# A change to a kernel

A Trainium2 kernel in raw Bass. Each change is traced through the code before it is run; then its result is given, and at the end why.

## The inputs

From the reference program:

~~~python
kernel_name = 'mk_vit_tower_d1_tok_img2048_r4_a6f3b7'
~~~

The reference program's inputs, by name, type and shape:

~~~text
x: float32 [16, 192, 64, 2]
L0_tok_log_dt: float32 [192]
L0_tok_B_ri: float32 [192, 64, 2]
L0_tok_inv_A_real: float32 [192, 64]
L0_tok_A_imag: float32 [192, 64]
L0_attn_weight_qkv: float32 [3072, 512]
L0_attn_weight_proj: float32 [512, 2048]
L0_ffn_router_weight: float32 [64, 512]
L0_ffn_router_bias: float32 [64]
L0_ffn_expert_bias: float32 [64, 512]
~~~

## The kernel

This version passes the check below. Parts that the changes do not touch are left out, as marked.

~~~python
from contextlib import ExitStack
import numpy as np
import concourse.bass as bass
from concourse import mybir
F32 = mybir.dt.float32
F16 = mybir.dt.float16
I32 = mybir.dt.int32
ALU = mybir.AluOpType
ACT = mybir.ActivationFunctionType
AX_X = mybir.AxisListType.X
RMAX = bass.bass_isa.ReduceOp.max
P = 128
BATCH, SEQ, MODES = 16, 192, 64
HID = 512
NKV, QPG, D = 4, 4, 128
NH = NKV * QPG
GROUP = QPG + 2
KT = HID // P
PAIRS = BATCH // 2
PT = 2 * SEQ
TT = PT // P
S0, S1 = P, SEQ - P
EXPERTS, TOP_K = 64, 8
EPS = 1e-5
NK_, NA, NJ = 16, HID // P, 8
NKA = NK_ + NA
NTAB = NKA + NJ
TAB_H = 32
CH = 8
CPG, NCH = TAB_H // CH, SEQ // CH
STORE_H = 16
BANK_H = 4
HHALF = SEQ // 2
X_SCALE = 2.0 ** 10
W_SCALE = 2.0 ** 14
QKV_STORE = 2.0 ** 9
P_SCALE = 2.0 ** 14
QKV_EVAC = QKV_STORE / (X_SCALE * W_SCALE)
OUT_EVAC = 1.0 / P_SCALE
NORM_FLOOR = 2.0 ** -60
MASKED = -1e30
ROUND = 1.5 * 2.0 ** 23
TWO_PI = 6.283185
# ... lines 44 to 47 left out
C_L = C_M1 + SEQ
C_OFF = C_L + NTAB
C_HALF = C_OFF + NTAB
C_ONE = C_HALF + 3
NCONST = C_ONE + 1
# ... lines 53 to 65 left out
RING = 5
def padded(g, prev, nxt):
    return prev and nxt and g < NKV - 1
# ... lines 69 to 89 left out
def body_tasks(prev, nxt):
    return [t for g in range(NKV) for t in slot_tasks(g, prev, nxt)]
TASKS = {
# ... lines 93 to 98 left out
SEGMENTS = list(TASKS)
ON_SCALAR = ("A", "V", "T", "D", "XX")
INDEX = {seg: {t: i for i, t in enumerate(ts)} for seg, ts in TASKS.items()}
SCALAR_INDEX = {seg: {t: i for i, t in enumerate([t for t in ts if t[0] in ON_SCALAR])} for seg, ts in TASKS.items()}
class Where:
    def __init__(self, seg, p):
        self.seg, self.p = seg, p
        self.prev = seg in ("mid", "last")
        self.next = seg in ("first", "mid")
class Signal:
    def __init__(self, sem, lead=0, first=0, mid=0, last=0, tail=0):
        self.sem = sem
        self.n = dict(lead=lead, first=first, mid=mid, last=last, tail=tail)
    def at(self, w, k):
        n, i = self.n, SEGMENTS.index(w.seg)
        before = sum(n[s] * (PAIRS - 2 if s == "mid" else 1) for s in SEGMENTS[:i])
        if w.seg != "mid":
            return before + k
        return w.p * n["mid"] + (before - n["mid"] + k)
def count(f):
    return {seg: f(seg) for seg in SEGMENTS}
def await_(eng, signal, w, k):
    v = signal.at(w, k)
    if not (isinstance(v, int) and v <= 0):
        eng.wait_ge(signal.sem, v)
def await_apart(eng, signal, w, k, spare):
    await_(eng, signal, w, k)
    if not isinstance(w.p, int):
        eng.sem_inc(spare, 1)
def vit_tower(nc, x, log_dt, b_ri, inv_a_real, a_imag, w_qkv, w_proj, r_weight, r_bias, e_bias, const, out):
    with ExitStack() as ctx:
        def sb(name, shape, dt=F32, c=ctx):
            return c.enter_context(nc.sbuf_tensor(name, shape, dt))
        def sem(name):
            return ctx.enter_context(nc.semaphore(name))
        h_dram = nc.dram_tensor("h_tokens", (BATCH * SEQ, HID), F32, kind="Internal").ap()
        out_rows = out.rearrange("c s l -> (c s) l")
        bank = [ctx.enter_context(nc.psum_tensor(f"bank{i}", [P, 512], F32)) for i in range(8)]
# ... lines 137 to 148 left out
        alpha, beta = wsc[:, 8:9], wsc[:, 10:11]
        one = ExitStack()
        G = sb("G", [P, 2, BATCH, SEQ], c=one)
        ht = sb("ht", [P, 2, STORE_H, P], c=one)
        x_a = ht[0:HHALF, :, :, :].rearrange("p i h b -> p (i h b)").rearrange("p (c s d m) -> p c s d m", c=BATCH // 2, s=2, d=2)
        phase_t = sb("phase_t", [P, TAB_H, NTAB], c=one)
        decay_t = sb("decay_t", [P, TAB_H, NTAB], c=one)
        sin_t = sb("sin_t", [P, 2, TAB_H, NTAB], c=one)
        cos_t = sb("cos_t", [P, 2, TAB_H, NTAB], c=one)
        pf_i = sb("pf_i", [P, 2, TAB_H, NA], c=one)
        pg = sb("pg", [P, 4, TAB_H, NA], c=one)
        ur = sb("ur", [P, SEQ], c=one)
        re = sb("re", [P, SEQ], c=one)
        fr = sb("fr", [P, SEQ], c=one)
        fi = sb("fi", [P, SEQ], c=one)
        junk = sb("junk", [P, 1024], F16, c=one)
        r_in = sb("r_in", [EXPERTS, HID], c=one)
        par = ExitStack()
        x_b = sb("x_b", [HHALF, BATCH // 2, 2, 2, 2 * MODES], c=par)
        par_in = sb("par_in", [HHALF, 2, 2, 2, MODES], c=par)
        b_in = sb("b_in", [HHALF, 2, 2, 2 * MODES], c=par)
        el = sb("el", [P, 2, SEQ], c=par)
        ev = sb("ev", [P, 4, 2, SEQ], c=par)
        pw = sb("pw", [P, 15, SEQ], c=par)
        bw = sb("bw", [P, 8, SEQ], c=par)
        par.close()
        QA = sb("QA", [P, 2, CH, NJ, NK_], c=one)
        QB = sb("QB", [P, 2, CH, NJ, NK_], c=one)
        CP = sb("CP", [P, 2, CH, NA, BATCH], c=one)
        CB = sb("CB", [P, 2, CH, NA, BATCH], c=one)
        one.close()
        results, weights = bank[0:3], bank[3:5]
        cos_j = bank[5][:, :].rearrange("p (i h j) -> p i h j", i=2, h=TAB_H)
        pf_r = bank[6][:, 0:2 * TAB_H * NA].rearrange("p (i h a) -> p i h a", i=2, h=TAB_H)
        CA = bank[7][:, :].rearrange("p (h a c) -> p h a c", h=CH, a=NA)
        H = sb("H", [P, TT, HID])
# ... lines 185 to 192 left out
        V = sb("V", [P, 2, TT, NKV * D], F16)
# ... lines 194 to 217 left out
        exps_made, norm_in, a_inverse, b_over_a, exp_less_one = (
            sem(s) for s in ("exps_made", "norm_in", "a_inverse", "b_over_a", "exp_less_one"))
        b_made = sem("b_made")
        decay_arg, decay, phase = sem("decay_arg"), sem("decay"), sem("phase")
        sines, cosines, sin_made, cos_made = (sem(s) for s in ("sines", "cosines", "sin_made", "cos_made"))
        cb_made, qb_made, cp_made = sem("cb_made"), sem("qb_made"), sem("cp_made")
# ... lines 224 to 253 left out
        LEAD, FIRST, LAST, TAIL = Where("lead", 0), Where("first", 0), Where("last", PAIRS - 1), Where("tail", PAIRS)
        def banks_of(w, g, b2, r2):
            return 1 + (b2 == 1 and r2 == 1 and padded(g, w.prev, w.next))
        def bodies(eng, lead, body, tail):
            lead(LEAD)
            body(FIRST)
            with eng.Fori(1, PAIRS - 1) as p:
                body(Where("mid", p))
            body(LAST)
            tail(TAIL)
        NG = NCH // CPG
        GT = 2 + BATCH
        W_TASKS = [("q", j) for j in range(NKV * GROUP)] + [("p", j, e) for j in range(KT) for e in range(0, NH, 4)]
        SQ_EACH, ROOTS = 3, 7
        NORM_MAX = ROOTS + 1
        W_FROM, W_EACH = ROOTS + 2, 3
        ARGS, SINES, SQUARED, POWERS = 0, 1, 2, 3
        BEHIND = 1
        def w_tasks(c):
            n = len(W_TASKS)
            return range(min(n, max(0, c - W_FROM) * W_EACH), min(n, max(0, c + 1 - W_FROM) * W_EACH))
        def head_pieces(part, j):
            if j < QPG:
                first = qT[:, part, :, j * S0:(j + 1) * S0]
                rest = qT[:, part, :, QPG * S0 + j * S1:QPG * S0 + (j + 1) * S1]
            else:
                first, rest = kT[:, part, :, 0:S0], kT[:, part, :, S0:SEQ]
            return [(first, lambda b: b[:, 0:2 * S0].rearrange("p (b s) -> p b s", b=2)),
                    (rest, lambda b: b[:, 2 * S0:PT].rearrange("p (b s) -> p b s", b=2))]
        def token_pieces(part, j):
            def piece(at, start, n):
                return (xT[:, part, :, at:at + n], lambda b: b[:, :].rearrange("p (k s) -> p k s", k=KT)[:, :, start:start + n])
            if j == 0:
                return [piece(0, 0, P)]
            if j == 1:
                return [piece(2 * S0, 0, S1), piece(S0, S1, P - S1)]
            return [piece(S0 + P - S1, 0, S1), piece(2 * S0 + S1, S1, S1)]
        def probs_out(part, i):
            if i < 2:
                return PT0[:, part, i, :, 0:S0]
            if i == 2:
                return PT0[:, part].rearrange("p b h s -> p (b h) s")[:, :, S0:SEQ]
            return PT1[:, part, :, :]
        def probs_in(b, i):
            if i < 2:
                return b[:, :].rearrange("p (h s) -> p h s", h=QPG)
            if i == 2:
                return b[:, :].rearrange("p (h s) -> p h s", h=2 * QPG)
            return b[:, 0:2 * P].rearrange("p (h s) -> p h s", h=QPG)
        def in_table(c):
            return c // CPG % 2, slice(CH * (c % CPG), CH * (c % CPG + 1))
        def j_of(t):
            return t.unsqueeze(3).broadcast_to([P, CH, NJ, NK_])
        def k_of(t):
            return t.unsqueeze(2).broadcast_to([P, CH, NJ, NK_])
        def g_of(r, c):
            return G[:, r, :, CH * c:CH * (c + 1)].rearrange("p c h -> p h c").unsqueeze(2).broadcast_to([P, CH, NA, BATCH])
        def a_of(t):
            return t.unsqueeze(3).broadcast_to([P, CH, NA, BATCH])
        def by_channel(v, g, n):
            return v[:, TAB_H * g:TAB_H * (g + 1)].unsqueeze(2).broadcast_to([P, TAB_H, n])
        def by_column(c0):
            return cst[:, c0:c0 + NTAB].unsqueeze(1).broadcast_to([P, TAB_H, NTAB])
        @block.sync
# ... lines 318 to 341 left out
            def load_h(w, q):
                sp.dma_start(H[:, :, :], h_dram[bass.ds(q * PT, PT), :].rearrange("(t p) l -> p t l", p=P)).then_inc(h_in.sem, 16)
            def lead(w):
                for i in range(2):
                    sp.wait_ge(ht_stored[i], 16 * NA * (SEQ // STORE_H // 2))
                load_h(w, 0)
            def body(w):
                if w.next:
                    await_(sp, xn_ready, w, 0)
                    load_h(w, w.p + 1)
                if w.prev:
                    await_(sp, acc_free, w, TT)
                sp.dma_start(Hr[:, :, :], h_dram[bass.ds(w.p * PT, PT), :].rearrange("(t p) l -> p t l", p=P)).then_inc(hr_in.sem, 16)
                if w.prev:
                    store_out(w, w.p - 1)
            def store_out(w, q):
                await_(sp, out_ready, w, 1)
                sp.dma_start(out_rows[bass.ds(q * PT, PT), :].rearrange("(t p) l -> p t l", p=P),
                             z[:, :, :]).then_inc(out_stored.sem, 16)
            def tail(w):
                store_out(w, PAIRS - 1)
                await_(sp, out_stored, w, 16)
            bodies(sp, lead, body, tail)
        @block.tensor
        def _(pe):
            pe.wait_ge(const_in, 16)
            na, nb = [0], [0]
            def bank_a():
                if na[0] >= len(results):
                    pe.wait_ge(a_free, na[0] - len(results) + 1)
                na[0] += 1
                return results[(na[0] - 1) % len(results)]
            def bank_b():
                if nb[0] >= len(weights):
                    pe.wait_ge(b_free, nb[0] - len(weights) + 1)
                nb[0] += 1
                return weights[(nb[0] - 1) % len(weights)]
# ... lines 379 to 431 left out
            def take(w, task):
                i = INDEX[w.seg][task]
                await_(pe, free, w, i + 1 - RING)
                return ring_bank[(ring_start(w) + i) % RING]
            def ready(w, task):
                await_(pe, free, w, INDEX[w.seg][task] + 1)
            def split_product(b, pairs_, rhs_of, lhs_of, last=True):
                n = len(pairs_)
                for i, t in enumerate(pairs_):
                    for c, (l, r) in enumerate(((0, 0), (0, 1), (1, 0))):
                        mm = pe.matmul(b, lhs_of(t, l), rhs_of(t, r), start=(i == 0 and c == 0),
                                       stop=(last and i == n - 1 and c == 2))
                return mm
            def xx(w):
                for j in range(TT):
                    await_(pe, xn_ready, w, j + 1)
                    b = take(w, ("XX", j))
                    for k in range(KT):
                        mm = pe.transpose(b[:, k * P:(k + 1) * P], xn[:, j, k * P:(k + 1) * P], ident)
                    mm.then_inc(full.sem, 1)
            def project(w, u, x_task):
                if x_task is not None:
                    ready(*x_task)
                for j in range(QPG + 1):
                    b = take(w, ("A", u, j))
                    row = GROUP * (u % NKV) + j
                    split_product(b[:, 0:PT], range(KT), lambda t, r: xT[:, r, t, :],
                                  lambda t, l: wq[:, row, l, t, :]).then_inc(full.sem, 1)
            def values(w):
                for t in range(TT):
                    b = take(w, ("V", t))
                    split_product(b[:, :], range(KT), lambda k, r: wq[:, QPG + 1::GROUP, r, k, :],
                                  lambda k, l: xT[:, l, k, t * P:(t + 1) * P]).then_inc(full.sem, 1)
# ... lines 465 to 495 left out
            def turn_z(w):
                for j in range(TT):
                    await_(pe, z_ready, w, j + 1)
                    b = take(w, ("Z", j))
                    for k in range(KT):
                        mm = pe.transpose(b[:, k * P:(k + 1) * P], z[:, j, k * P:(k + 1) * P], ident)
                    mm.then_inc(full.sem, 1)
            def logits(w):
                ready(w, ("Z", TT - 1))
                b = take(w, ("LG",))
                for j in range(TT):
                    for k in range(KT):
                        mm = pe.matmul(b[:, j * EXPERTS:(j + 1) * EXPERTS], zT[:, j, k, :], rwT[:, k, :],
                                       start=(k == 0), stop=(k == KT - 1))
                mm.then_inc(full.sem, 1)
            def turn_weights(w):
                b = take(w, ("WT",))
                await_apart(pe, w_ready, w, 1, pe_passed)
                for j in range(TT):
                    mm = pe.transpose(b[0:EXPERTS, j * P:(j + 1) * P], lg[:, 0, j, :], ident)
                mm.then_inc(full.sem, 1)
            def experts(w):
                ready(w, ("WT",))
                for j in range(TT):
                    b = take(w, ("EB", j))
                    pe.matmul(b[:, :], wT[:, j, :], eb[:, :], start=True, stop=True).then_inc(full.sem, 1)
            def lead(w):
                xx(w)
                project(w, 0, (w, ("XX", TT - 1)))
            def body(w):
                for g in range(NKV):
                    if g == 0:
                        if w.seg == "first":
                            await_(pe, free, LEAD, INDEX["lead"][("A", 0, QPG)] + 1)
                        elif w.seg == "mid":
                            await_(pe, free, w, INDEX["mid"][("A", NKV, QPG)] + 1 - len(TASKS["mid"]))
                        else:
                            await_(pe, free, w, INDEX["mid"][("A", NKV, QPG)] + 1 - len(TASKS["mid"]))
                    else:
                        ready(w, ("A", g, QPG))
# ... lines 536 to 540 left out
                    if g == 0 and w.prev:
                        await_(pe, free, w, INDEX["mid"][("D", NKV - 1, 1, 1)] + 1 - len(TASKS["mid"]))
                    if g > 0 or w.prev:
                        output_group(w, (g - 1) % NKV, (0, 1) if g > 0 else (0,))
# ... lines 545 to 572 left out
            def output_group(w, g, tiles):
                if g < NKV - 1:
                    ready(w, ("D", g, 1, 1))
                for j in tiles:
                    if g == 0 and w.prev:
                        await_(pe, acc_free, w, j + 1)
                    for h in range(QPG):
                        for c, (l, r) in enumerate(((0, 0), (0, 1), (1, 0))):
                            mm = pe.matmul(acc[j][:, :], oT[:, l, h, j * P:(j + 1) * P], wp[:, :, g * QPG + h, r, :],
                                           start=(g == 0 and h == 0 and c == 0), stop=(g == NKV - 1 and h == QPG - 1 and c == 2))
                    if g == NKV - 1:
                        mm.then_inc(acc_full.sem, 1)
            def tail(w):
                await_(pe, free, LAST, INDEX["last"][("D", NKV - 1, 1, 1)] + 1)
                output_group(w, NKV - 1, range(TT))
                turn_z(w)
                logits(w)
                turn_weights(w)
                experts(w)
            bodies(pe, lead, body, tail)
        @block.scalar
        def _(act):
            na = [0]
            def bank_a():
                na[0] += 1
                act.wait_ge(a_full, na[0])
                return results[(na[0] - 1) % len(results)]
            def cp(out_, in_):
                return act.activation(out_, in_, ACT.Copy)
            b = bank_a()
            cp(pw[:, 0, :], b[:, 0:SEQ])
            cp(el[:, 1, :], b[:, SEQ:2 * SEQ]).then_inc(a_free, 1)
            b = bank_a()
            cp(pw[:, 1:3, :], b[:, 0:2 * SEQ].rearrange("p (k h) -> p k h", k=2)).then_inc(a_free, 1)
            def moduli(g):
                act.wait_ge(decay_arg, g + 1)
                act.activation(decay_t[:, :, :], decay_t[:, :, :], ACT.Exp).then_inc(decay, 1)
            def sine_values(g):
                i = g % 2
                if g >= 2:
                    act.wait_ge(qb_made, CPG * (g - 1))
                    act.wait_ge(cp_made, CPG * (g - 1))
                act.wait_ge(phase, g + 1)
                act.activation(cos_t[:, i], phase_t[:, :, :], ACT.Sin, scale=TWO_PI / 2).then_inc(act1, 1)
                act.activation(sin_t[:, i, :, 0:NKA], phase_t[:, :, 0:NKA], ACT.Sin, scale=TWO_PI)
                act.activation(sin_t[:, i, :, NKA:], phase_t[:, :, NKA:], ACT.Sin, scale=-TWO_PI).then_inc(sines, 1)
            def cosine_values(g):
                i = g % 2
                act.wait_ge(act1, 2 * g + 1)
                act.activation(cos_t[:, i], cos_t[:, i], ACT.Square).then_inc(act1, 1)
                act.wait_ge(act1, 2 * g + 2)
                act.activation(cos_t[:, i], cos_t[:, i], ACT.Identity, scale=-2.0, bias=cst[:, C_ONE:C_ONE + 1]).then_inc(cosines, 1)
            for c in range(0, BATCH, 2):
                for r in range(2):
# ... lines 627 to 629 left out
            act.wait_ge(trig_in, 1)
            act.activation(pw[:, 6, :], re[:, :], ACT.Tanh, scale=0.5).then_inc(trig, 1)
            act.activation(pw[:, 7, :], pw[:, 5, :], ACT.Sin, scale=TWO_PI).then_inc(trig, 1)
            act.activation(pw[:, 8, :], pw[:, 5, :], ACT.Sin, scale=TWO_PI / 2).then_inc(trig, 1)
            moduli(0)
            sine_values(0)
# ... lines 636 to 638 left out
            n_sq = [0]
            def square(n):
                for i in range(n_sq[0], min(20, n_sq[0] + n)):
                    if i == 0:
                        act.wait_ge(wq_loaded, 16)
                    if i == 12:
                        act.wait_ge(wp_loaded, 16)
                    src = wq_flat[:, i * 1024:(i + 1) * 1024] if i < 12 else wp_flat[:, (i - 12) * 1024:(i - 11) * 1024]
                    if i:
                        act.wait_ge(squares, i)
                    act.activation(junk[:, :], src, ACT.Square, scale=2.0 ** -7, accum_out=sq[:, i:i + 1]).then_inc(squares, 1)
                n_sq[0] += n
            def table_part(c):
                g = c // CPG + 1
                if g < NG:
                    if c % CPG == ARGS:
                        moduli(g)
                    if c % CPG == SINES:
                        sine_values(g)
                    if c % CPG == SQUARED:
                        cosine_values(g)
            for c in range(BEHIND):
                table_part(c)
            for c in range(NCH):
                table_part(c + BEHIND)
                if c < ROOTS:
                    square(SQ_EACH)
                if c == ROOTS:
                    act.wait_ge(norms, 1)
                    act.activation(wsc[:, 2:4], wsc[:, 0:2], ACT.Sqrt, scale=2.0 ** 14).then_inc(roots, 1)
                store, h0 = divmod(CH * c, STORE_H)
                if h0 == 0 and store >= 2:
                    act.wait_ge(ht_stored[store % 2], 16 * NA * (store // 2))
                for h in range(h0, h0 + CH, BANK_H):
# ... lines 673 to 675 left out
                    for t in w_tasks(c)[:1] if h == h0 else w_tasks(c)[1:]:
# ... lines 677 to 682 left out
                        else:
                            hi = wp[:, W_TASKS[t][1], W_TASKS[t][2]:W_TASKS[t][2] + 4, 0, :]
                        act.activation(hi, src, ACT.Copy, scale=s_q if W_TASKS[t][0] == "q" else s_p).then_inc(b_hi, 1)
            act.preload_act_table(ACT.Exp)
            def copy_part(w, task, pieces, scale=1.0):
                i = INDEX[w.seg][task]
                await_(act, full, w, i + 1)
                b = ring_bank[(ring_start(w) + i) % RING]
                for out_, in_of in pieces:
                    ins = act.activation(out_, in_of(b), ACT.Copy, scale=scale)
                ins.then_inc(part_hi.sem, 1)
            def project(w, u):
                for j in range(QPG + 1):
                    copy_part(w, ("A", u, j), head_pieces(0, j), QKV_EVAC)
            def xx(w):
                for j in range(TT):
                    copy_part(w, ("XX", j), token_pieces(0, j), X_SCALE)
            def lead(w):
                xx(w)
                project(w, 0)
            def router_exp(w):
                await_(act, lg_in, w, 1)
                act.activation(lg[:, 1], lg[:, 0], ACT.Exp).then_inc(lg_exp.sem, 1)
            def body(w):
                for g in range(NKV):
# ... lines 708 to 731 left out
        def _(pool):
            npool = [0]
            def own(ins):
                npool[0] += 1
                ins.then_inc(pool1, 1)
                pool.wait_ge(pool1, npool[0])
            def decay_args(g):
                if g:
                    pool.wait_ge(sin_made, g)
                    pool.wait_ge(cos_made, g)
                pool.tensor_tensor(decay_t[:, :, :], by_channel(re, g, NTAB), by_column(C_L), ALU.mult).then_inc(decay_arg, 1)
            def table(g):
                i = g % 2
                pool.wait_ge(decay, g + 1)
                pool.wait_ge(sines, g + 1)
                own(pool.tensor_tensor(sin_t[:, i], sin_t[:, i], decay_t[:, :, :], ALU.mult))
                pool.tensor_tensor(pg[:, 2], sin_t[:, i, :, NK_:NKA], by_channel(fr, g, NA), ALU.mult).then_inc(sin_made, 1)
                pool.wait_ge(cos_made, g + 1)
                own(pool.tensor_tensor(pg[:, 3], cos_t[:, i, :, NK_:NKA], by_channel(fi, g, NA), ALU.mult))
                pool.wait_ge(sin_made, g + 1)
                own(pool.tensor_tensor(pf_i[:, i], pg[:, 2], pg[:, 3], ALU.add))
            pool.wait_ge(const_in, 16)
            pool.wait_ge(exps_made, 1)
            pool.wait_ge(a_free, 2)
            a_im, b_re, b_im = (pw[:, i, :] for i in range(3))
            a_re = ev[:, 2, 1, :]
            pool.tensor_tensor(bw[:, 4, :], a_re, a_re, ALU.mult)
            own(pool.tensor_tensor(bw[:, 5, :], a_im, a_im, ALU.mult))
            pool.tensor_tensor(bw[:, 0, :], bw[:, 4, :], bw[:, 5, :], ALU.add).then_inc(norm_in, 1)
            pool.tensor_tensor(bw[:, 2, :], b_im, a_im, ALU.mult)
            own(pool.tensor_tensor(bw[:, 3, :], b_re, a_re, ALU.mult))
            own(pool.tensor_tensor(bw[:, 6, :], bw[:, 2, :], bw[:, 3, :], ALU.subtract))
            pool.tensor_tensor(bw[:, 4, :], b_re, a_im, ALU.mult)
            own(pool.tensor_tensor(bw[:, 5, :], b_im, a_re, ALU.mult))
            own(pool.tensor_tensor(bw[:, 7, :], bw[:, 4, :], bw[:, 5, :], ALU.add))
            pool.wait_ge(trig_in, 1)
            decay_args(0)
            pool.wait_ge(a_inverse, 1)
            pool.tensor_tensor(bw[:, 2, :], bw[:, 6, :], bw[:, 1, :], ALU.mult)
            own(pool.tensor_tensor(bw[:, 3, :], bw[:, 7, :], bw[:, 1, :], ALU.mult))
            pool.sem_inc(b_over_a, 1)
            pool.wait_ge(exp_less_one, 1)
            pool.tensor_tensor(bw[:, 4, :], pw[:, 14, :], bw[:, 2, :], ALU.mult)
            own(pool.tensor_tensor(bw[:, 5, :], pw[:, 13, :], bw[:, 3, :], ALU.mult))
            pool.tensor_tensor(fi[:, :], bw[:, 4, :], bw[:, 5, :], ALU.subtract).then_inc(b_made, 1)
            pool.wait_ge(b_made, 2)
            table(0)
            for c in range(NCH):
                g = c // CPG
                if c % CPG == ARGS and g + 1 < NG:
                    decay_args(g + 1)
                if c % CPG == POWERS and g + 1 < NG:
                    table(g + 1)
                if c == NORM_MAX:
                    pool.wait_ge(roots, 1)
                    pool.partition_all_reduce(wsc[:, 4:6], wsc[:, 2:4], P, RMAX).then_inc(norm_max, 1)
                i, hs = in_table(c)
                if c == 0:
                    pool.wait_ge(a_free, GT)
                if c >= 2:
                    pool.wait_ge(cp_made, c - 1)
                    pool.wait_ge(a_full, GT + CH // BANK_H * (c - 1))
                pool.tensor_tensor(CB[:, c % 2], g_of(1, c), a_of(pf_i[:, i, hs]), ALU.mult).then_inc(cb_made, 1)
                pool.tensor_tensor(QB[:, c % 2], j_of(sin_t[:, i, hs, NKA:]), k_of(sin_t[:, i, hs, 0:NK_]), ALU.mult).then_inc(qb_made, 1)
            def normalise(w, g):
                for b2 in range(2):
                    await_(pool, recips, w, 2 * g + b2 + 1)
                    pool.tensor_tensor(P0[:, b2], P0[:, b2], rec[:, b2, 0:QPG].unsqueeze(2).broadcast_to([P, QPG, S0]), ALU.mult)
                    r1 = rec[:, b2, QPG:6].unsqueeze(2)
                    pool.tensor_tensor(P1[:, :, b2, 0:S0], P1[:, :, b2, 0:S0], r1.broadcast_to([P, 2, S0]), ALU.mult)
                    pool.tensor_tensor(P2[:, :, b2], P1[:, :, b2, S0:SEQ], r1.broadcast_to([P, 2, S1]), ALU.mult).then_inc(probs.sem, 1)
            def root(w, which, var, done):
                await_(pool, var, w, 1)
                pool.tensor_tensor(rstd[:, which, 1], rstd[:, which, 0], cst[:, C_HALF:C_HALF + TT], ALU.pow).then_inc(done.sem, 1)
            def body(w):
                for g in range(NKV):
                    normalise(w, g)
                    if g == 1 and w.prev:
                        root(w, 1, f_var, f_rstd)
                    if g == 1 and w.next:
                        root(w, 0, x_var, x_rstd)
            bodies(pool, lambda w: root(w, 0, x_var, x_rstd), body, lambda w: root(w, 1, f_var, f_rstd))
        @block.vector
        def _(dve):
            nd = [0]
            def own(ins):
                nd[0] += 1
                ins.then_inc(dve1, 1)
                dve.wait_ge(dve1, nd[0])
            def tt(o, a, b, op):
                own(dve.tensor_tensor(o, a, b, op))
            def ts(o, a, s1, s2, op0, op1):
                own(dve.tensor_scalar(o, a, s1, s2, op0, op1))
            def stt(o, a, s, b, op0, op1):
                own(dve.scalar_tensor_tensor(out=o, in0=a, scalar=s, in1=b, op0=op0, op1=op1))
            def low_weights(t):
                dve.wait_ge(b_hi, t + 1)
                task = W_TASKS[t]
                src = weights[t % len(weights)][:, :].rearrange("p (k d) -> p k d", k=4)
                if task[0] == "q":
                    hi, lo = wq[:, task[1], 0, :, :], wq[:, task[1], 1, :, :]
                else:
                    hi, lo = (wp[:, task[1], task[2]:task[2] + 4, i, :] for i in range(2))
                dve.scalar_tensor_tensor(out=lo, in0=src, scalar=s_q if task[0] == "q" else s_p, in1=hi,
                                         op0=ALU.mult, op1=ALU.subtract).then_inc(b_free, 1)
            dve.wait_ge(par_loaded, 16 * 7)
            dve.wait_ge(a_free, 2)
# ... lines 839 to 848 left out
            own(dve.tensor_scalar(e3.bitcast(I32), e0.bitcast(I32), 23, None, ALU.logical_shift_left, ALU.bypass))
            dve.scalar_tensor_tensor(out=e2, in0=e2, scalar=1.0, in1=e3, op0=ALU.add, op1=ALU.mult).then_inc(exps_made, 1)
            dve.wait_ge(exps_made, 1)
            dt, a = ev[:, 2, 0, :], ev[:, 2, 1, :]
# ... lines 853 to 859 left out
            ts(r(5), r(3), 0.5, None, ALU.mult, ALU.bypass)
            ts(r(4), r(5), ROUND, -ROUND, ALU.add, ALU.add)
            own(dve.tensor_tensor(r(5), r(5), r(4), ALU.subtract))
            dve.tensor_copy(r(4), r(5)).then_inc(trig_in, 1)
            def phases(g):
                if g:
                    dve.wait_ge(cosines, g)
                if g >= 2:
                    dve.wait_ge(cp_made, CPG * (g - 1))
                    dve.wait_ge(qb_made, CPG * (g - 1))
                tt(phase_t[:, :, :], by_channel(ur, g, NTAB), by_column(C_L), ALU.mult)
                tt(phase_t[:, :, :], phase_t[:, :, :], by_column(C_OFF), ALU.add)
                ts(cos_t[:, g % 2], phase_t[:, :, :], ROUND, -ROUND, ALU.add, ALU.add)
                dve.tensor_tensor(phase_t[:, :, :], phase_t[:, :, :], cos_t[:, g % 2], ALU.subtract).then_inc(phase, 1)
            def table(g):
                i = g % 2
                dve.wait_ge(decay, g + 1)
                dve.wait_ge(cosines, g + 1)
                own(dve.tensor_tensor(cos_t[:, i, :, 0:NKA], cos_t[:, i, :, 0:NKA], decay_t[:, :, 0:NKA], ALU.mult))
                dve.tensor_tensor(cos_j[:, i], cos_t[:, i, :, NKA:], decay_t[:, :, NKA:], ALU.mult).then_inc(cos_made, 1)
                tt(pg[:, 0], cos_t[:, i, :, NK_:NKA], by_channel(fr, g, NA), ALU.mult)
                dve.wait_ge(sin_made, g + 1)
                tt(pg[:, 1], sin_t[:, i, :, NK_:NKA], by_channel(fi, g, NA), ALU.mult)
                tt(pf_r[:, i], pg[:, 0], pg[:, 1], ALU.subtract)
            phases(0)
            dve.wait_ge(norm_in, 1)
            ts(bw[:, 0, :], bw[:, 0, :], 0.5, None, ALU.mult, ALU.bypass)
            dve.reciprocal(bw[:, 1, :], bw[:, 0, :]).then_inc(a_inverse, 1)
            dve.wait_ge(trig, 3)
            t_, sy, qy = r(6), r(7), r(8)
            ts(r(9), t_, -1.0, 1.0, ALU.mult, ALU.add)
            own(dve.reciprocal(r(10), r(9)))
            stt(r(9), t_, 2.0, r(10), ALU.mult, ALU.mult)
            tt(r(10), qy, qy, ALU.mult)
# ... lines 894 to 896 left out
            ts(r(13), r(12), -1.0, 1.0, ALU.mult, ALU.add)
            stt(r(14), r(9), 1.0, r(11), ALU.add, ALU.mult)
            tt(r(13), r(13), r(9), ALU.mult)
            dve.tensor_tensor(r(13), r(13), r(12), ALU.subtract).then_inc(exp_less_one, 1)
            dve.wait_ge(exp_less_one, 1)
            dve.wait_ge(b_over_a, 1)
            tt(r(10), r(13), bw[:, 2, :], ALU.mult)
            tt(r(11), r(14), bw[:, 3, :], ALU.mult)
            dve.tensor_tensor(fr[:, :], r(10), r(11), ALU.add).then_inc(b_made, 1)
            dve.wait_ge(b_made, 2)
            table(0)
            for c in range(NCH):
                g = c // CPG
                i, hs = in_table(c)
                for t in w_tasks(c - 2)[2:] if c >= 2 else ():
                    low_weights(t)
                if c % CPG == ARGS and g + 1 < NG:
                    phases(g + 1)
                if c % CPG == POWERS and g + 1 < NG:
                    table(g + 1)
                if c == ROOTS:
                    dve.wait_ge(squares, 20)
                    own(dve.tensor_reduce(wsc[:, 0:1], sq[:, 0:12], AX_X, ALU.add))
                    own(dve.tensor_reduce(wsc[:, 1:2], sq[:, 12:20], AX_X, ALU.add))
                    dve.tensor_scalar(wsc[:, 0:2], wsc[:, 0:2], NORM_FLOOR, None, ALU.max, ALU.bypass).then_inc(norms, 1)
                if c == W_FROM:
                    dve.wait_ge(norm_max, 1)
# ... lines 924 to 935 left out
                if c:
                    dve.wait_ge(cp_made, c)
                own(dve.tensor_tensor(CA, g_of(0, c), a_of(pf_r[:, i, hs]), ALU.mult))
                dve.tensor_tensor(QA[:, c % 2], j_of(cos_j[:, i, hs]), k_of(cos_t[:, i, hs, 0:NK_]), ALU.mult)
                for t in w_tasks(c - 1)[:1] if c else ():
                    low_weights(t)
                dve.wait_ge(cb_made, c + 1)
                dve.tensor_tensor(CP[:, c % 2], CA, CB[:, c % 2], ALU.subtract).then_inc(cp_made, 1)
                for t in w_tasks(c - 1)[1:2] if c else ():
                    low_weights(t)
# ... lines 946 to 948 left out
            dve.wait_ge(b_full, t + 1)
            dve.tensor_copy(rwT[:, :, :], weights[t % len(weights)][:, 0:KT * EXPERTS].rearrange("p (k e) -> p k e", k=KT)).then_inc(b_free, 1)
            steps = [0]
            def step(w, ins, apart=False):
                steps[0] += 1
                ins.then_inc(vec.sem, 1)
                if apart:
                    await_apart(dve, vec, w, steps[0], dve_passed)
                else:
                    await_(dve, vec, w, steps[0])
            def of(w, task):
                i = INDEX[w.seg][task]
                return ring_bank[(ring_start(w) + i) % RING]
            def low_part(w, task, pieces, hi_pieces, scale, banks=1):
                await_(dve, part_hi, w, SCALAR_INDEX[w.seg][task] + 1)
                for (lo, in_of), (hi, _) in zip(pieces, hi_pieces):
                    ins = dve.scalar_tensor_tensor(out=lo, in0=in_of(of(w, task)), scalar=scale, in1=hi,
                                                   op0=ALU.mult, op1=ALU.subtract)
                ins.then_inc(free.sem, banks)
            def h_stats(w):
                await_apart(dve, h_in, w, 16, dve_passed)
                for j in range(TT):
                    ins = dve.bn_stats(stat[:, 0, j, 0:6], H[:, j, :])
                step(w, ins, apart=True)
                normal(w, 0, x_var, vec, steps[0])
            def normal(w, which, var, signal, k):
                await_apart(dve, signal, w, k, dve_passed)
                for j in range(TT):
                    ins = dve.bn_aggr(mv[:, which, j, :], stat[:, which, j, 0:6])
                step(w, ins)
                dve.tensor_scalar(rstd[:, which, 0], mv[:, which, :, 1], EPS, None, ALU.add, ALU.bypass).then_inc(var.sem, 1)
            def x_norm(w):
                await_(dve, x_rstd, w, 1)
                for j in range(TT):
                    dve.tensor_scalar(xn[:, j, :], H[:, j, :], mv[:, 0, j, 0:1], rstd[:, 0, 1, j:j + 1],
                                      ALU.subtract, ALU.mult).then_inc(xn_ready.sem, 1)
            def xx(w):
                for j in range(TT):
                    low_part(w, ("XX", j), token_pieces(1, j), token_pieces(0, j), X_SCALE)
            def project(w, u, j):
                low_part(w, ("A", u, j), head_pieces(1, j), head_pieces(0, j), QKV_EVAC)
            def mask_max(w, g, b2):
# ... lines 991 to 1000 left out
                await_(dve, free, w, INDEX[w.seg][("S", g, b2, 1)] + 1)
                dve.tensor_scalar(nmx[:, b2, :], mx[:, b2, :], wsc[:, 9:10], None, ALU.mult, ALU.bypass).then_inc(neg_max.sem, 1)
            def reciprocals(w, g, b2):
                await_(dve, exps, w, 2 * g + b2 + 1)
                dve.reciprocal(rec[:, b2, :], sums[:, b2, :]).then_inc(recips.sem, 1)
            def residual(w):
                await_(dve, hr_in, w, 0)
                await_(dve, out_ready, w, 0)
                for j in range(TT):
                    await_(dve, acc_full, w, j + 1)
                    dve.scalar_tensor_tensor(out=h2[:, j, :], in0=acc[j][:, :], scalar=beta, in1=Hr[:, j, :],
                                             op0=ALU.mult, op1=ALU.add).then_inc(acc_free.sem, 1)
                for j in range(TT):
                    await_(dve, acc_free, w, j + 1)
                    ins = dve.bn_stats(stat[:, 1, j, 0:6], h2[:, j, :])
                step(w, ins, apart=True)
                normal(w, 1, f_var, vec, steps[0])
            def z_norm(w):
                await_(dve, f_rstd, w, 1)
                await_(dve, out_stored, w, 0)
                for j in range(TT):
                    dve.tensor_scalar(z[:, j, :], h2[:, j, :], mv[:, 1, j, 0:1], rstd[:, 1, 1, j:j + 1],
                                      ALU.subtract, ALU.mult).then_inc(z_ready.sem, 1)
            def z_turned(w):
                for j in range(TT):
                    await_(dve, full, w, INDEX[w.seg][("Z", j)] + 1)
                    dve.tensor_copy(zT[:, j], of(w, ("Z", j))[:, :].rearrange("p (k s) -> p k s", k=KT)).then_inc(free.sem, 1)
            def router_in(w):
                await_(dve, full, w, INDEX[w.seg][("LG",)] + 1)
                dve.tensor_tensor(lg[:, 0], of(w, ("LG",))[:, 0:TT * EXPERTS].rearrange("p (t e) -> p t e", t=TT),
                                  rb[:, :].unsqueeze(1).broadcast_to([P, TT, EXPERTS]), ALU.add).then_inc(free.sem, 1)
                await_(dve, free, w, INDEX[w.seg][("LG",)] + 1)
                step(w, dve.tensor_reduce(small[:, 0, :], lg[:, 0], AX_X, ALU.max))
                dve.tensor_tensor(lg[:, 0], lg[:, 0], small[:, 0, :].unsqueeze(2).broadcast_to([P, TT, EXPERTS]),
                                  ALU.subtract).then_inc(lg_in.sem, 1)
            def router_out(w):
                await_(dve, lg_exp, w, 1)
# ... lines 1038 to 1054 left out
            def weights_turned(w):
                await_(dve, full, w, INDEX[w.seg][("WT",)] + 1)
                dve.tensor_copy(wT[:, :, :], of(w, ("WT",))[0:EXPERTS, 0:TT * P].rearrange("p (t s) -> p t s", t=TT)).then_inc(free.sem, 1)
            def finish(w):
                for j in range(TT):
                    await_(dve, full, w, INDEX[w.seg][("EB", j)] + 1)
                    dve.tensor_tensor(z[:, j, :], of(w, ("EB", j))[:, :], h2[:, j, :], ALU.add).then_inc(free.sem, 1)
                await_(dve, free, w, INDEX[w.seg][("EB", TT - 1)] + 1)
                dve.tensor_copy(small[:, 0, :], small[:, 1, :]).then_inc(out_ready.sem, 1)
            def lead(w):
                steps[0] = 0
                h_stats(w)
                x_norm(w)
                xx(w)
                for j in range(QPG + 1):
                    project(w, 0, j)
                assert steps[0] == vec.n["lead"]
# ... lines 1072 to 1116 left out
            def tail(w):
                steps[0] = 0
                residual(w)
                z_norm(w)
                z_turned(w)
                router_in(w)
                router_out(w)
                weights_turned(w)
                finish(w)
            bodies(dve, lead, body, tail)
def ring_start(w):
    at, n = 0, {}
    for seg in SEGMENTS:
        n[seg] = at
        at = (at + len(TASKS[seg])) % RING
    assert len(TASKS["mid"]) % RING == 0
    return n[w.seg]
_INS = ["x", "L0_tok_log_dt", "L0_tok_B_ri", "L0_tok_inv_A_real", "L0_tok_A_imag", "L0_attn_weight_qkv",
        "L0_attn_weight_proj", "L0_ffn_router_weight", "L0_ffn_router_bias", "L0_ffn_expert_bias"]
def kernel(**inputs):
# ... lines 1137 to 1140 left out
    for name in _INS:
        a = np.ascontiguousarray(inputs[name])
        arrays[f"in_{name}"] = a
        args.append(nc.dram_tensor(f"in_{name}", a.shape, mybir.dt.from_np(a.dtype), kind="ExternalInput").ap())
    arrays["shape_constants"] = shape_constants()
    args.append(nc.dram_tensor("shape_constants", (P, NCONST), F32, kind="ExternalInput").ap())
    out = nc.dram_tensor("out", (BATCH, SEQ, HID), F32, kind="ExternalOutput").ap()
# ... lines 1148 to 1151 left out
~~~

## The check

Each version is built for the chip and then run in the instruction-level simulator with its race detector on. The run must end, and the outputs must be finite and agree with the reference within bounds. A version can fail by a data race, a semaphore race, a deadlock, NaN or inf, wrong values, a read of memory that it has not written, or a refusal by the build. The simulator fills memory that was never written with NaN and refuses most reads of bytes that still belong to an earlier tile. The race detector takes semaphore waits and drains, with what follows from them, as order. Queue order serves between TensorE's matmuls and transposes, except in the row-tile case below; on another engine it does not order a compute instruction's write after an earlier compute instruction's read, whatever the distance. It also counts as data races, when nothing orders them, two engines on one PSUM bank and 32-partition quadrant, reads included; two matmuls from different row tiles of one tiling mode into one bank and quadrant; and two Pool instructions in which different Q7 cores both read or both write the same 16 partitions, the cores being counted from each operand's start partition. A wait on an engine's compute instruction covers its earlier compute instructions. Most reads of SBUF or PSUM bytes last written under another tensor's name are refused, padding included.

## Change 1, to the kernel above

~~~diff
--- before.py
+++ after.py
@@ -152,7 +152,8 @@
         ht = sb("ht", [P, 2, STORE_H, P], c=one)
         x_a = ht[0:HHALF, :, :, :].rearrange("p i h b -> p (i h b)").rearrange("p (c s d m) -> p c s d m", c=BATCH // 2, s=2, d=2)
         phase_t = sb("phase_t", [P, TAB_H, NTAB], c=one)
-        decay_t = sb("decay_t", [P, TAB_H, NTAB], c=one)
+        whole = sb("whole", [P, TAB_H, NTAB], c=one)
+        decay_t = sb("decay_t", [P, 2, TAB_H, NTAB], c=one)
         sin_t = sb("sin_t", [P, 2, TAB_H, NTAB], c=one)
         cos_t = sb("cos_t", [P, 2, TAB_H, NTAB], c=one)
         pf_i = sb("pf_i", [P, 2, TAB_H, NA], c=one)
@@ -170,7 +171,8 @@
         el = sb("el", [P, 2, SEQ], c=par)
         ev = sb("ev", [P, 4, 2, SEQ], c=par)
         pw = sb("pw", [P, 15, SEQ], c=par)
-        bw = sb("bw", [P, 8, SEQ], c=par)
+        ab_rows = sb("ab_rows", [P, 2, SEQ], c=par)
+        bw = [ev[:, i, k, :] for i in (0, 1, 3) for k in range(2)] + [ab_rows[:, k, :] for k in range(2)]
         par.close()
         QA = sb("QA", [P, 2, CH, NJ, NK_], c=one)
         QB = sb("QB", [P, 2, CH, NJ, NK_], c=one)
@@ -264,14 +266,16 @@
         NG = NCH // CPG
         GT = 2 + BATCH
         W_TASKS = [("q", j) for j in range(NKV * GROUP)] + [("p", j, e) for j in range(KT) for e in range(0, NH, 4)]
-        SQ_EACH, ROOTS = 3, 7
+        SQ_FIRST, SQ_EACH, ROOTS = 4, 2, 8
         NORM_MAX = ROOTS + 1
-        W_FROM, W_EACH = ROOTS + 2, 3
-        ARGS, SINES, SQUARED, POWERS = 0, 1, 2, 3
-        BEHIND = 1
+        W_FROM, W_TO = ROOTS + 2, NCH
+        ARGS, PHASES, MODULI, SINES, SQUARED, POWERS = -2, -2, -2, -1, 0, 2
+        def table_at(c, part):
+            g, rest = divmod(c - part, CPG)
+            return g + 1 if rest == 0 and 0 < g + 1 < NG else None
         def w_tasks(c):
-            n = len(W_TASKS)
-            return range(min(n, max(0, c - W_FROM) * W_EACH), min(n, max(0, c + 1 - W_FROM) * W_EACH))
+            start, end = (len(W_TASKS) * min(max(i - W_FROM, 0), W_TO - W_FROM) // (W_TO - W_FROM) for i in (c, c + 1))
+            return range(start, end)
         def head_pieces(part, j):
             if j < QPG:
                 first = qT[:, part, :, j * S0:(j + 1) * S0]
@@ -606,7 +610,7 @@
             cp(pw[:, 1:3, :], b[:, 0:2 * SEQ].rearrange("p (k h) -> p k h", k=2)).then_inc(a_free, 1)
             def moduli(g):
                 act.wait_ge(decay_arg, g + 1)
-                act.activation(decay_t[:, :, :], decay_t[:, :, :], ACT.Exp).then_inc(decay, 1)
+                act.activation(decay_t[:, g % 2], decay_t[:, g % 2], ACT.Exp).then_inc(decay, 1)
             def sine_values(g):
                 i = g % 2
                 if g >= 2:
@@ -648,19 +652,14 @@
                         act.wait_ge(squares, i)
                     act.activation(junk[:, :], src, ACT.Square, scale=2.0 ** -7, accum_out=sq[:, i:i + 1]).then_inc(squares, 1)
                 n_sq[0] += n
-            def table_part(c):
-                g = c // CPG + 1
-                if g < NG:
-                    if c % CPG == ARGS:
-                        moduli(g)
-                    if c % CPG == SINES:
-                        sine_values(g)
-                    if c % CPG == SQUARED:
-                        cosine_values(g)
-            for c in range(BEHIND):
-                table_part(c)
+            def table_parts(c):
+                for part, make in ((MODULI, moduli), (SINES, sine_values), (SQUARED, cosine_values)):
+                    if table_at(c, part):
+                        make(table_at(c, part))
+            for c in range(-CPG, 0):
+                table_parts(c)
             for c in range(NCH):
-                table_part(c + BEHIND)
+                table_parts(c)
                 if c < ROOTS:
                     square(SQ_EACH)
                 if c == ROOTS:
@@ -736,15 +735,15 @@
                 ins.then_inc(pool1, 1)
                 pool.wait_ge(pool1, npool[0])
             def decay_args(g):
-                if g:
-                    pool.wait_ge(sin_made, g)
-                    pool.wait_ge(cos_made, g)
-                pool.tensor_tensor(decay_t[:, :, :], by_channel(re, g, NTAB), by_column(C_L), ALU.mult).then_inc(decay_arg, 1)
+                if g >= 2:
+                    pool.wait_ge(sin_made, g - 1)
+                    pool.wait_ge(cos_made, g - 1)
+                pool.tensor_tensor(decay_t[:, g % 2], by_channel(re, g, NTAB), by_column(C_L), ALU.mult).then_inc(decay_arg, 1)
             def table(g):
                 i = g % 2
                 pool.wait_ge(decay, g + 1)
                 pool.wait_ge(sines, g + 1)
-                own(pool.tensor_tensor(sin_t[:, i], sin_t[:, i], decay_t[:, :, :], ALU.mult))
+                own(pool.tensor_tensor(sin_t[:, i], sin_t[:, i], decay_t[:, i], ALU.mult))
                 pool.tensor_tensor(pg[:, 2], sin_t[:, i, :, NK_:NKA], by_channel(fr, g, NA), ALU.mult).then_inc(sin_made, 1)
                 pool.wait_ge(cos_made, g + 1)
                 own(pool.tensor_tensor(pg[:, 3], cos_t[:, i, :, NK_:NKA], by_channel(fi, g, NA), ALU.mult))
@@ -755,33 +754,36 @@
             pool.wait_ge(a_free, 2)
             a_im, b_re, b_im = (pw[:, i, :] for i in range(3))
             a_re = ev[:, 2, 1, :]
-            pool.tensor_tensor(bw[:, 4, :], a_re, a_re, ALU.mult)
-            own(pool.tensor_tensor(bw[:, 5, :], a_im, a_im, ALU.mult))
-            pool.tensor_tensor(bw[:, 0, :], bw[:, 4, :], bw[:, 5, :], ALU.add).then_inc(norm_in, 1)
-            pool.tensor_tensor(bw[:, 2, :], b_im, a_im, ALU.mult)
-            own(pool.tensor_tensor(bw[:, 3, :], b_re, a_re, ALU.mult))
-            own(pool.tensor_tensor(bw[:, 6, :], bw[:, 2, :], bw[:, 3, :], ALU.subtract))
-            pool.tensor_tensor(bw[:, 4, :], b_re, a_im, ALU.mult)
-            own(pool.tensor_tensor(bw[:, 5, :], b_im, a_re, ALU.mult))
-            own(pool.tensor_tensor(bw[:, 7, :], bw[:, 4, :], bw[:, 5, :], ALU.add))
+            pool.tensor_tensor(bw[4], a_re, a_re, ALU.mult)
+            own(pool.tensor_tensor(bw[5], a_im, a_im, ALU.mult))
+            pool.tensor_tensor(bw[0], bw[4], bw[5], ALU.add).then_inc(norm_in, 1)
+            pool.tensor_tensor(bw[2], b_im, a_im, ALU.mult)
+            own(pool.tensor_tensor(bw[3], b_re, a_re, ALU.mult))
+            own(pool.tensor_tensor(bw[6], bw[2], bw[3], ALU.subtract))
+            pool.tensor_tensor(bw[4], b_re, a_im, ALU.mult)
+            own(pool.tensor_tensor(bw[5], b_im, a_re, ALU.mult))
+            own(pool.tensor_tensor(bw[7], bw[4], bw[5], ALU.add))
             pool.wait_ge(trig_in, 1)
             decay_args(0)
             pool.wait_ge(a_inverse, 1)
-            pool.tensor_tensor(bw[:, 2, :], bw[:, 6, :], bw[:, 1, :], ALU.mult)
-            own(pool.tensor_tensor(bw[:, 3, :], bw[:, 7, :], bw[:, 1, :], ALU.mult))
+            pool.tensor_tensor(bw[2], bw[6], bw[1], ALU.mult)
+            own(pool.tensor_tensor(bw[3], bw[7], bw[1], ALU.mult))
             pool.sem_inc(b_over_a, 1)
             pool.wait_ge(exp_less_one, 1)
-            pool.tensor_tensor(bw[:, 4, :], pw[:, 14, :], bw[:, 2, :], ALU.mult)
-            own(pool.tensor_tensor(bw[:, 5, :], pw[:, 13, :], bw[:, 3, :], ALU.mult))
-            pool.tensor_tensor(fi[:, :], bw[:, 4, :], bw[:, 5, :], ALU.subtract).then_inc(b_made, 1)
+            pool.tensor_tensor(bw[4], pw[:, 14, :], bw[2], ALU.mult)
+            own(pool.tensor_tensor(bw[5], pw[:, 13, :], bw[3], ALU.mult))
+            pool.tensor_tensor(fi[:, :], bw[4], bw[5], ALU.subtract).then_inc(b_made, 1)
             pool.wait_ge(b_made, 2)
             table(0)
+            def table_parts(c):
+                for part, make in ((ARGS, decay_args), (POWERS, table)):
+                    if table_at(c, part):
+                        make(table_at(c, part))
+            for c in range(-CPG, 0):
+                table_parts(c)
             for c in range(NCH):
                 g = c // CPG
-                if c % CPG == ARGS and g + 1 < NG:
-                    decay_args(g + 1)
-                if c % CPG == POWERS and g + 1 < NG:
-                    table(g + 1)
+                table_parts(c)
                 if c == NORM_MAX:
                     pool.wait_ge(roots, 1)
                     pool.partition_all_reduce(wsc[:, 4:6], wsc[:, 2:4], P, RMAX).then_inc(norm_max, 1)
@@ -863,28 +865,25 @@
             dve.tensor_copy(r(4), r(5)).then_inc(trig_in, 1)
             def phases(g):
                 if g:
-                    dve.wait_ge(cosines, g)
-                if g >= 2:
-                    dve.wait_ge(cp_made, CPG * (g - 1))
-                    dve.wait_ge(qb_made, CPG * (g - 1))
+                    dve.wait_ge(sines, g)
                 tt(phase_t[:, :, :], by_channel(ur, g, NTAB), by_column(C_L), ALU.mult)
                 tt(phase_t[:, :, :], phase_t[:, :, :], by_column(C_OFF), ALU.add)
-                ts(cos_t[:, g % 2], phase_t[:, :, :], ROUND, -ROUND, ALU.add, ALU.add)
-                dve.tensor_tensor(phase_t[:, :, :], phase_t[:, :, :], cos_t[:, g % 2], ALU.subtract).then_inc(phase, 1)
+                ts(whole[:, :, :], phase_t[:, :, :], ROUND, -ROUND, ALU.add, ALU.add)
+                dve.tensor_tensor(phase_t[:, :, :], phase_t[:, :, :], whole[:, :, :], ALU.subtract).then_inc(phase, 1)
             def table(g):
                 i = g % 2
                 dve.wait_ge(decay, g + 1)
                 dve.wait_ge(cosines, g + 1)
-                own(dve.tensor_tensor(cos_t[:, i, :, 0:NKA], cos_t[:, i, :, 0:NKA], decay_t[:, :, 0:NKA], ALU.mult))
-                dve.tensor_tensor(cos_j[:, i], cos_t[:, i, :, NKA:], decay_t[:, :, NKA:], ALU.mult).then_inc(cos_made, 1)
+                own(dve.tensor_tensor(cos_t[:, i, :, 0:NKA], cos_t[:, i, :, 0:NKA], decay_t[:, i, :, 0:NKA], ALU.mult))
+                dve.tensor_tensor(cos_j[:, i], cos_t[:, i, :, NKA:], decay_t[:, i, :, NKA:], ALU.mult).then_inc(cos_made, 1)
                 tt(pg[:, 0], cos_t[:, i, :, NK_:NKA], by_channel(fr, g, NA), ALU.mult)
                 dve.wait_ge(sin_made, g + 1)
                 tt(pg[:, 1], sin_t[:, i, :, NK_:NKA], by_channel(fi, g, NA), ALU.mult)
                 tt(pf_r[:, i], pg[:, 0], pg[:, 1], ALU.subtract)
             phases(0)
             dve.wait_ge(norm_in, 1)
-            ts(bw[:, 0, :], bw[:, 0, :], 0.5, None, ALU.mult, ALU.bypass)
-            dve.reciprocal(bw[:, 1, :], bw[:, 0, :]).then_inc(a_inverse, 1)
+            ts(bw[0], bw[0], 0.5, None, ALU.mult, ALU.bypass)
+            dve.reciprocal(bw[1], bw[0]).then_inc(a_inverse, 1)
             dve.wait_ge(trig, 3)
             t_, sy, qy = r(6), r(7), r(8)
             ts(r(9), t_, -1.0, 1.0, ALU.mult, ALU.add)
@@ -900,20 +899,23 @@
             dve.tensor_tensor(r(13), r(13), r(12), ALU.subtract).then_inc(exp_less_one, 1)
             dve.wait_ge(exp_less_one, 1)
             dve.wait_ge(b_over_a, 1)
-            tt(r(10), r(13), bw[:, 2, :], ALU.mult)
-            tt(r(11), r(14), bw[:, 3, :], ALU.mult)
+            tt(r(10), r(13), bw[2], ALU.mult)
+            tt(r(11), r(14), bw[3], ALU.mult)
             dve.tensor_tensor(fr[:, :], r(10), r(11), ALU.add).then_inc(b_made, 1)
             dve.wait_ge(b_made, 2)
             table(0)
+            def table_parts(c):
+                for part, make in ((PHASES, phases), (POWERS, table)):
+                    if table_at(c, part):
+                        make(table_at(c, part))
+            for c in range(-CPG, 0):
+                table_parts(c)
             for c in range(NCH):
                 g = c // CPG
                 i, hs = in_table(c)
                 for t in w_tasks(c - 2)[2:] if c >= 2 else ():
                     low_weights(t)
-                if c % CPG == ARGS and g + 1 < NG:
-                    phases(g + 1)
-                if c % CPG == POWERS and g + 1 < NG:
-                    table(g + 1)
+                table_parts(c)
                 if c == ROOTS:
                     dve.wait_ge(squares, 20)
                     own(dve.tensor_reduce(wsc[:, 0:1], sq[:, 0:12], AX_X, ALU.add))
~~~

### Trace

**Step 1. Hunks in order.**
- Buffers: new `whole`; `decay_t` gets two slots; `bw` becomes a list over `ev[:, 0/1/3, k]` and `ab_rows`.
- Constants: `SQ_FIRST, SQ_EACH, ROOTS = 4, 2, 8`, with `NORM_MAX` and `W_FROM` following; new part offsets, `table_at`, and a new `w_tasks`.
- Scalar: `moduli` uses slot `g % 2`; `table_parts` replaces `table_part`, with a pre-loop from -4.
- Pool: `decay_args` waits later; `table` reads the slot; `bw[k]` replaces `bw[:, k, :]`; new `table_parts`.
- Vector: `phases` waits on `sines` and writes `whole`; `table` reads the slot; new `table_parts`.

**Step 2. Space.** NTAB = 16 + 4 + 8 = 28, so one table is 32·28·4 = 3584 bytes. `whole` and the second decay slot add 7168 bytes; `bw` falls from 6144 to 1536. At the peak that holds the `par` tensors the net growth is 2560 bytes per partition. The tensors on lines 137 to 148 are left out, so the total cannot be formed. No refusal can be shown.

**Step 3. `bw` inside `ev`.** Are live rows of `ev` destroyed? Pool starts after `pool.wait_ge(exps_made, 1)` and writes rows 0, 1 and 3 of `ev` plus `ab_rows`; its `a_re` and the Vector engine's `dt` sit in row 2, which the list omits. Lines 839 to 848 and 853 to 859 are left out, so a late read of rows 0, 1 or 3 cannot be checked. Each printed `bw[k]` is written before it is read, with the former waits: `bw[0]` through `norm_in`, `bw[1]` through `a_inverse`, `bw[2]` and `bw[3]` through `b_over_a`.

The later tensors over this space: QA through CB hold 24576 bytes, and `x_b`, `par_in`, `b_in` and `el` hold 22016, so CB's tail covers the first 2560 bytes of `ev`, that is `bw[0..2]` and part of `bw[3]`. CB is written after Pool's `pool.wait_ge(b_made, 2)`, whose Vector increment follows the reads of `bw[2]` and `bw[3]`. That closes it.

**Step 4. `table_at`.** CPG = 4, NG = 6, NCH = 24. For part -2: c = -2 gives divmod(0, 4) = (0, 0), so table 1; c = 2 gives table 2; c = 14 gives table 5; c = 18 gives 6, rejected. SINES = -1: tables 1, 2, 5 at c = -1, 3, 15. SQUARED = 0: at c = 0, 4, 16. POWERS = 2: at c = 2, 6, 18. Table 1 is made at c = 2 and first used at c = 4; table 5 at 18 for c = 20. Negative c such as -4 with part 2 gives (-2, 2), hence None. Indices hold.

**Step 5. Decay slots.** Does `decay_args(2)` overwrite slot 0 while it is read? It waits for `sin_made` 1 and `cos_made` 1. The Pool read in `table(0)` is closed by `own` before the `sin_made` increment. The Vector reads of slot 0 both precede or carry the `cos_made` increment. For g = 1, slot 1 has no earlier reader. `moduli(g)` waits `decay_arg` g + 1. Ordered.

**Step 6. Phase and cosine slots.** `phases(g)` waits `sines` g, which is incremented by the last activation reading `phase_t` for g - 1; a wait on a compute instruction covers the engine's earlier compute instructions, including the cosine activation. `whole` is written and read on the Vector engine, and `ts` waits on its own increment. The reuse waits removed from `phases` remain in `sine_values`: for g = 2 it waits `qb_made` 4 and `cp_made` 4, so chunks 0 to 3 are done with slot 0 of `sin_t` and `cos_t`. The Vector reads of `cos_t` for `QA` precede the matching `cp_made` increment. Ordered.

**Step 7. Early circular waits.** At c = 3 the Scalar engine waits for `cp_made` 4 before evacuating chunk 3. The Vector engine at c = 3 needs `cb_made` 4; Pool at c = 3 needs `cp_made` 2 and `a_full` 18 + 2·2 = 22, the matmuls of chunks 0 and 1, whose banks the Scalar engine frees in earlier trips. The Vector `table(1)` at c = 2 needs `cosines` 2, produced by the Scalar engine at c = 0. No printed cycle here; lines 924 to 935 are left out.

**Step 8. Weight tasks.** There are 24 + 16 = 40 tasks over 14 trips: c = 10 gives 0..1, c = 11 gives 2..4, c = 23 gives 37..39. The Vector leftovers are on lines 946 to 948, left out, so that end is not judged.

**Step 9. Squares.** Are all 20 still produced? The calls are `if c < ROOTS: square(SQ_EACH)`, and `square(n)` runs `range(n_sq[0], min(20, n_sq[0] + n))`. In the passing version 7 calls of 3 give 21, capped at 20. Now 8 calls of 2 give exactly 16: c = 0 makes 0 and 1, c = 3 makes 6 and 7, c = 7 makes 14 and 15. `SQ_FIRST` = 4 would make up 20, but no changed line uses it, and the unchanged left-out lines cannot name a constant that did not exist before. The gap before the definition, 636 to 638, cannot call `square` either. Gaps inside the loop (673 to 675, 677 to 682) surround bank evacuation and weight halves; the 21 counted from the printed calls already met the passing count.

**Step 10. The consequence.** `squares` stops at 16. At c = 8 the Vector engine runs `dve.wait_ge(squares, 20)` before the two reductions over `sq[:, 0:12]` and `sq[:, 12:20]`. The Scalar engine at c = 8 skips `square`, since 8 < 8 is false, and waits for `norms` 1. That increment comes only from the Vector instruction behind the wait for 20. Each waits on the other, and no printed later trip would call `square`. Pool reaches c = 9 at most and stops at `roots` 1. The Trainium skill's hang page names an unsatisfiable set of semaphore waits as a usual kernel-level cause.

**Step 11. Weighing.** The table pipeline is ordered by its printed waits, and no earlier race or unwritten read was found. The 16-versus-20 count stops the run on every schedule at chunk 8, before any output. Space and the left-out lines are lesser doubts. The forecast is a deadlock between the Scalar and Vector engines over `squares` and `norms`.

Verdict before the run: it deadlocks (chance of passing: 3 in 100).

### Result

The version deadlocked.

~~~text
DeadlockException: Deadlock detected!
simulate(): machine quiescent with 12 timeline(s) still parked — deadlock:
  The program has branches, so an instruction said to be still to come may never run.
  Core 0: DVE is stuck at I-5407 (TensorReduce, kernel.py:921): squares (Sem117) is 16 and must be >= 20. Everything found on this core that adds to it has run; ACT I-3941 (Activation, kernel.py:653) is the last in program order.
  Core 0: SP is stuck at I-90 (DMACopy, kernel.py:344): a_free (Sem108) is 34 and must be >= 38. ACT I-3954 (Activation, kernel.py:605) would add 1, but comes 2 instructions after I-3951, where ACT is stuck; 31 more instructions would add to it.
  Core 0: ACT is stuck at I-3951 (Activation, kernel.py:667): norms (Sem118) is 0 and must be >= 1. DVE I-5411 (TensorScalarPtr, kernel.py:923) would add 1, but comes 2 instructions after I-5407, where DVE is stuck.
  Core 0: PE is stuck at I-436 (EventSemaphore, just before kernel.py:412): cp_made (Sem137) is 8 and must be >= 9. DVE I-5418 (TensorTensor, kernel.py:945) would add 
~~~

## Trying a fix

Steps 9 and 10 found it. The Vector reduction at 921 wants `squares` 20 and has 16; Scalar, at 667, wants `norms` 1 and has 0. `SQ_FIRST` = 4 is defined but never passed to `square`. The repair must issue those four before the chunk loop. The PE row is cut.

~~~diff
--- before.py
+++ after.py
@@ -659,4 +659,5 @@
             for c in range(-CPG, 0):
                 table_parts(c)
+            square(SQ_FIRST)
             for c in range(NCH):
                 table_parts(c)
~~~

Four squares before the loop and eight trips of two give 20, so the reductions and `norms` can proceed. The wait for `wq_loaded` still follows `sine_values(1)`, and square 12 still falls in trip 4, as in the passing version. No space is added. The risks are what the hang hid: the weight leftovers on lines 946 to 948, and later scheduling of 40 tasks over 14 trips. A pass is likely. Chance of passing: 85 in 100.

The patched version passed the check.

The pass confirms that 4 + 16 squares release the reductions, and that no second fault was hidden; it was not run on a chip. The patch cures the fault and gives up nothing of the change. "must issue those four before the chunk loop" is too narrow: `if c < ROOTS` could pass a larger count in one trip, since only all 20 before the `norms` wait are needed. The forecast's "weight leftovers" guessed at left-out lines.

## Why change 1 failed

The rule comes from the code: a wait for more increments than exist never ends. The passing kernel was protected by its product, seven calls of three, 21, capped at 20 by `min(20, ...)`; the change retuned both factors and left the remainder to a constant that no line used. A chip would hang too; the Trainium skill's page on hangs lists unsatisfiable semaphore waits as a cause.

The trace in hindsight. Steps 9 and 10 decided it, and they hold. Steps 3, 7, 8 and 9 leaned on left-out lines. The message settles step 9's, since everything found that adds to `squares` had run. The failing run went through the `ev` reuse of step 3 without a race report, but does not settle its values or the end of the weight tasks in step 8; that it built shows that the tensors fit, which step 2 left open. The patched version keeps the same buffers, the same reuse and the same `w_tasks`, and it passed.

To carry over. When a change retunes how many pieces of work each loop trip does, multiply trips by pieces, compare with every wait on their total, and check that each new constant is used.
